# A change to a kernel

A Trainium2 kernel in raw Bass. Each change is traced through the code before it is run; then its result is given, and at the end why.

## The inputs

From the reference program:

~~~python
kernel_name = 'mk_adj_preln_d4_adj_r2_5a9217'
~~~

The reference program's inputs, by name, type and shape:

~~~text
x: float32 [2048, 128]
adj: float32 [2048, 2048]
L0_gnn_weight: float32 [128, 128]
L0_gnn_att_weight: float32 [4, 64]
L2_gnn_W: float32 [3, 128, 128]
L3_gnn_W: float32 [128, 128]
L3_gnn_a: float32 [1, 256]
~~~

## The kernel

This version passes the check below. Parts that the changes do not touch are left out, as marked.

~~~python
import math
import concourse.bass as bass
from concourse import mybir
from contextlib import ExitStack
F32 = mybir.dt.float32
F32R = mybir.dt.float32r
I32 = mybir.dt.int32
BF16 = mybir.dt.bfloat16
ALU = mybir.AluOpType
ACT = mybir.ActivationFunctionType
AX_X = mybir.AxisListType.X
P = 128
N = 2048
T = N // P
# ... lines 15 to 20 left out
GT = 4
NG = T // GT
# ... lines 23 to 34 left out
def gnn_stack(nc, x, adj, w0, att0, w2, w3, a3, out):
    ctx = ExitStack()
    with ctx:
# ... lines 38 to 196 left out
        proj_ready = sem("proj_ready")
# ... lines 198 to 202 left out
        bc_copied = sem("bc_copied")
# ... lines 204 to 232 left out
        exp3_ready = sem("exp3_ready")
# ... lines 234 to 289 left out
        def apart(engine):
            engine.sem_inc(passed, 1)
# ... lines 292 to 339 left out
        def _(sp):
# ... lines 341 to 350 left out
            for q in range(NG):
                ts = slice(GT * q, GT * q + GT)
                sp.wait_ge(x_final, q + 1)
                sp.dma_start(outT[:, ts, :], X[:, ts, :]).then_inc(stored, 16)
            sp.wait_ge(stored, 16 * NG)
        @block.gpsimd
        def _(pool):
            for free, count in CREDIT.items():
                pool.sem_inc(free, count)
# ... lines 360 to 369 left out
            def rstd_of(layer):
                for q in range(NG):
                    ts = slice(GT * q, GT * q + GT)
                    pool.wait_ge(var_ready, NG * layer + q + 1)
                    nc.gpsimd.tensor_tensor(rstd[:, ts], var[:, ts], power[:, ts], ALU.pow).then_inc(rstd_ready, 1)
# ... lines 375 to 382 left out
            rstd_of(0)
            pool.wait_ge(logits_ready, 1)
            pool.wait_ge(exp0_ready, 3)
            nc.gpsimd.affine_select(out=tri[:, :], in_=onesb[:, :], compare_op=ALU.is_ge, fill=0.0, base=0,
                                    pattern=[[1, P]], channel_multiplier=-1).then_inc(pieces0_ready, 1)
            count = 1
            for q in range(4):
                ts = slice(4 * q, 4 * q + 4)
                nc.gpsimd.tensor_tensor(rest0[:, :, 0:H * F1].rearrange("p t (h f) -> p t h f", f=F1), WH[:, ts, :, :],
                                        vcol[:, ts, :].unsqueeze(3).to_broadcast([P, 4, H, F1]),
                                        ALU.mult).then_inc(pieces0_ready, 1)
                nc.gpsimd.tensor_copy(rest0[:, :, H * F1:WC], WX[:, ts, H * F1:WC]).then_inc(pieces0_ready, 1)
                count += 2
                pool.wait_ge(pieces0_ready, count)
                for k, (dst, x0, x1) in enumerate((
                        (whp[:, ts, 0, :], rest0[:, :, :], None),
                        (rest0[:, :, :], rest0[:, :, :], whp[:, ts, 0, :]),
                        (whp[:, ts, 1, :], rest0[:, :, :], None),
                        (whp[:, ts, 2, :], rest0[:, :, :], whp[:, ts, 1, :]))):
                    if x1 is None:
                        step = nc.gpsimd.tensor_copy(dst, x0)
                    else:
                        step = nc.gpsimd.tensor_tensor(dst, x0, x1, ALU.subtract)
                    step.then_inc(pieces0_ready, 1)
                    count += 1
                    pool.wait_ge(pieces0_ready, count)
            def over_all():
                for n in range(16):
                    diagonal(diag[n % 2], c1col[:, n // 4, 4 * (n % 4):4 * (n % 4) + 4], n)
                pool.wait_ge(guard_ready, 5)
                pool.wait_ge(bc_copied, 16)
                with pool.Fori(0, 2) as g:
                    for e in range(2):
                        h = 2 * g + e
                        pool.wait_ge(oT_ready, 4 * g + 2 * e + 2)
                        nc.gpsimd.tensor_copy(whc[e][:, :, :], WH[:, :, bass.ds(h, 1), :].rearrange("p t o f -> p t (o f)")).then_inc(cur_ready, 1)
                        nc.gpsimd.tensor_copy(cc[e][:, :], c1col[:, bass.ds(h, 1), :].rearrange("p o t -> p (o t)")).then_inc(cur_ready, 1)
                        nc.gpsimd.tensor_copy(cc2[e][:, :], c2col[:, bass.ds(h, 1), :].rearrange("p o t -> p (o t)")).then_inc(cur_ready, 1)
                        for half in range(2):
                            for k in range(4):
                                col = (pmcol, p2col)[k // 2]
                                t0 = HT * half + 4 * (k % 2)
                                diagonal(diag[k % 2], col[:, bass.ds(h, 1), t0:t0 + 4].rearrange("p o t -> p (o t)"),
                                         16 + 16 * g + 8 * e + 4 * half + k)
                pool.wait_ge(bc_bank, 48)
            def row_diagonals(it, b):
                pool.wait_ge(rows_bank, it + 1)
                if not isinstance(it, int):
                    apart(pool)
                nc.gpsimd.tensor_tensor(rows[b % 2][:, :, :], ident[:, :].unsqueeze(1).to_broadcast([P, H, P]),
                                        qcol[:, bass.ds(it, 1), :].rearrange("p o h -> p (o h)").unsqueeze(2)
                                        .to_broadcast([P, H, P]), ALU.mult).then_inc(rows_ready, 1)
            def by_slots():
                row_diagonals(0, 0)
                row_diagonals(1, 1)
                with pool.Fori(1, HT) as g:
                    for k in range(2):
                        row_diagonals(2 * g + k, k)
                pool.sem_inc(diag_ready, 48)
            choose(pool, 0, by_slots, over_all)
            def rstd_group(layer, q):
                ts = slice(GT * q, GT * q + GT)
                pool.wait_ge(var_ready, NG * layer + q + 1)
                nc.gpsimd.tensor_tensor(rstd[:, ts], var[:, ts], power[:, ts], ALU.pow).then_inc(rstd_ready, 1)
            def even_tile(t, done):
                pool.wait_ge(mm_bank, done)
                nc.gpsimd.tensor_copy(Ar[t % 4][:, :, :], AT[:, :, t * P:t * P + P]).then_inc(ar_even, 1)
            rstd_of(1)
            rstd_of(2)
            for t in range(0, T, 2):
                even_tile(t, T + max(0, t - 3))
            for t in range(0, T, 2):
                even_tile(t, 2 * T + t - 3)
                if t % 4 == 2 and t >= 6:
                    rstd_group(3, t // 4 - 1)
            def t_diagonal(q):
                pool.wait_ge(exp3_ready, q + 1)
                diagonal(diag3[q % 2], t3[:, slice(GT * q, GT * q + GT)], 48 + q)
            t_diagonal(0)
            t_diagonal(1)
            rstd_group(3, NG - 1)
            t_diagonal(2)
            t_diagonal(3)
            def over_all3():
                n0 = 52
                pool.wait_ge(logits_ready, 2)
                pool.wait_ge(qt_ready, NG)
                pool.wait_ge(bc_bank, n0)
                pool.wait_ge(bc_copied, n0)
                for k in range(8):
                    diagonal(diag3[k % 2], (c3, r3)[k // 4][:, 4 * (k % 4):4 * (k % 4) + 4], n0 + k)
                pool.wait_ge(bc_bank, n0 + 8)
                pool.wait_ge(bc_copied, n0 + 8)
                def z_step(jt, s=None):
                    for q in range(2):
                        if s is not None:
                            pool.wait_ge(lo_ready, 2 * s + q + 1)
                            if not isinstance(s, int):
                                apart(pool)
                        nc.gpsimd.tensor_tensor(zb[q][:, :, :],
                                                cB3[:, bass.ds(jt * P, P)].unsqueeze(1).to_broadcast([P, HT, P]),
                                                r3[:, HT * q:HT * q + HT].unsqueeze(2).to_broadcast([P, HT, P]),
                                                ALU.add).then_inc(z_ready, 1)
                def lo_step(s, jt, b):
                    for q in range(2):
                        pool.wait_ge(den_ready, 2 * s + q + 1)
                        qs = slice(HT * q, HT * q + HT)
                        nc.gpsimd.tensor_tensor(den_lo[b][:, qs, :], zb[q][:, :, :], den_hi[b][:, qs, :].bitcast(F32),
                                                ALU.subtract).then_inc(lo_ready, 1)
                    if isinstance(jt, int) and jt == T - 1:
                        if s == T - 1:
                            z_step(0, s)
                    else:
                        z_step(jt + 1, s)
                def att_step(s, jt, b, half):
                    for c in range(2):
                        pool.wait_ge(rec_ready, 2 * s + c + 1)
                        nc.gpsimd.tensor_tensor(mx[c][:, :], dT[c][:, :], mx[c][:, :], ALU.mult).then_inc(att_ready, 1)
                z_step(0)
                steps(pool, lo_step, att_step)
                pool.wait_ge(u_bank, 4)
            def times_own(it, b, c):
                pool.wait_ge(own3_ready, it + 1)
                pool.wait_ge(y_ready, 4 * it + c + 1)
                own = dTc[b][:, 4 * c:4 * c + 4, :].rearrange("p j i -> p (j i)")
                nc.gpsimd.tensor_tensor(own, own, yc[b][c][:, :], ALU.mult).then_inc(yd_ready, 1)
            def tile3(it, b):
                times_own(it, b, 0)
                times_own(it, b, 1)
                times_own(it, b, 2)
                times_own(it, b, 3)
            def by_slots3():
                sweep(pool, tile3)
                pool.wait_ge(num3_bank, 4 * (T - 1) + 8)
            choose(pool, 3, by_slots3, over_all3)
            for t in range(0, T, 2):
                even_tile(t, 3 * T + max(0, t - 3))
        @block.scalar
        def _(act):
            act.dma_start(W0[:, :], w0).then_inc(w_loaded, 16)
            act.dma_start(attB[:, :, :].rearrange("p h f -> p (h f)"),
                          att0.rearrange("h f -> (h f)").partition_broadcast(P)).then_inc(w_loaded, 16)
            act.dma_start(W2[:, :, :], w2.rearrange("k o c -> o k c")).then_inc(w_loaded, 16)
            act.dma_start(W3[:, 0:D], w3).then_inc(w_loaded, 16)
            act.dma_start(a3B[:, :, :].rearrange("p k f -> p (k f)"),
                          a3.rearrange("o f -> (o f)").partition_broadcast(P)).then_inc(w_loaded, 16)
            def turn_h(dst, use):
                for q in range(4):
                    act.wait_ge(hT_banks, 4 * use + q + 1)
                    nc.scalar.copy(dst[:, q * BANK:(q + 1) * BANK], bank[q][:, :]).then_inc(hT_ready, 1)
            def convert(g, b):
                act.wait_ge(a_loaded[b], 16 * g + 16)
                nc.scalar.copy(A[:, bass.ds(2 * g + b, 1), :].rearrange("p o n -> p (o n)"), a32[b][:, :]).then_inc(a_ready, 1)
            for it in range(4):
                convert(it // 2, it % 2)
            turn_h(hT0, 0)
            with act.Fori(2, 4) as g:
                for b in range(2):
                    convert(g, b)
            act.wait_ge(guard_ready, 1)
            nc.scalar.activation(qcol[:, :, :], qcol[:, :, :], ACT.Exp, scale=-0.8).then_inc(exp0_ready, 1)
# ... lines 544 to 549 left out
            def over_all():
                for n in range(16):
                    act.wait_ge(bc_bank, n + 1)
                    nc.scalar.copy(cB[n // 4][:, (n % 4) * BANK:(n % 4 + 1) * BANK], bank[4 + n % 2][:, :]).then_inc(bc_copied, 1)
                with act.Fori(0, 2) as g:
                    for e in range(2):
                        for half in range(2):
                            u = 4 * g + 2 * e + half
                            for k in range(4):
# ... lines 559 to 561 left out
                                nc.scalar.copy((pmB, p2B)[k // 2][:, lo:lo + BANK], bank[4 + k % 2][:, :]).then_inc(bc_copied, 1)
                            act.wait_ge(bc_copied, 16 + 4 * u + 4)
                            act.wait_ge(cur_ready, 6 * g + 3 * e + 3)
                            hs = slice(HALF * half, HALF * half + HALF)
# ... lines 566 to 589 left out
            def by_slots():
                rounds(act, slot_copies, previous_output)
                copy_output(T - 1)
                act.sem_inc(bc_copied, 48)
# ... lines 594 to 639 left out
            def projected2(q):
                for t in range(GT * q, GT * q + GT):
                    act.wait_ge(proj_banks, 4 + t + 1)
                    nc.scalar.copy(ys[:, t, :], bank[4 + t % 4][:, 0:3 * D]).then_inc(proj_ready, 1)
            def projected3(q):
                act.wait_ge(proj_banks, 4 + T + 2 * q + 1)
                nc.scalar.copy(XW[:, GT * q:GT * q + 3, :].rearrange("p t f -> p (t f)"), bank[4][:, 0:3 * (D + 2)])
                nc.scalar.copy(XW[:, GT * q + 3, :], bank[7][:, 0:D + 2]).then_inc(proj_ready, 1)
                act.wait_ge(proj_ready, 4 + T + q + 1)
                ts = slice(GT * q, GT * q + GT)
                nc.scalar.activation(q3[:, ts].unsqueeze(2), XW[:, ts, D:D + 1], ACT.Exp, scale=0.99).then_inc(q3_ready, 1)
                act.wait_ge(proj_banks, 4 + T + 2 * q + 2)
                js = slice(q * BANK, q * BANK + BANK)
# ... lines 653 to 663 left out
            for q in range(NG):
                act.wait_ge(bc_bank, 48 + q + 1)
                nc.scalar.copy(tB3[:, q * BANK:q * BANK + BANK], bank[6 - 4 * (q % 2)][:, :]).then_inc(bc_copied, 1)
            def broadcast_copies(n0):
                act.wait_ge(bc_copied, n0)
                for k in range(8):
                    act.wait_ge(bc_bank, n0 + k + 1)
                    nc.scalar.copy((cB3, rB3)[k // 4][:, (k % 4) * BANK:(k % 4 + 1) * BANK], bank[4 + k % 2][:, :]).then_inc(bc_copied, 1)
                act.wait_ge(bc_copied, n0 + 8)
# ... lines 673 to 733 left out
        def _(pe):
# ... lines 735 to 740 left out
            def broadcast(dg, n, b):
                pe.wait_ge(diag_ready, n + 1)
                if not isinstance(n, int) or n >= 2:
                    pe.wait_ge(bc_copied, n - 1)
# ... lines 745 to 758 left out
            pe.wait_ge(proj_ready, 4)
# ... lines 760 to 857 left out
            def by_slots():
                pe.wait_ge(pieces0_ready, 25)
                broadcast_rows(0, 0)
                gather(0, 0)
                rounds(pe, prepare, slot_output)
                pe.sem_inc(bc_bank, 48)
            choose(pe, 0, by_slots, over_all)
            def product(adjacency, pieces, number, columns, turn=None, project=None):
                pe.wait_ge(pieces_ready, NG * number + NG)
                for q in range(NG):
                    with pe.Fori(0, GT // 2) as g:
                        for b in range(2):
                            pe.wait_ge(mm_copied, T * number + GT * q + 2 * g + b + 1)
                            for kt in range(T):
                                last = nc.tensor.matmul(bank[b][:, 0:columns],
                                                        adjacency[:, kt, bass.ds((GT * q + 2 * g + b) * P, P)],
                                                        pieces[:, kt, 0:columns], start=kt == 0, stop=kt == T - 1)
                            last.then_inc(mm_bank, 1)
                    if turn is not None and q >= 1:
                        turn(q - 1)
                    if turn is not None and q >= 2:
                        project(q - 2)
                if turn is not None:
                    project(NG - 2)
                    turn(NG - 1)
                    project(NG - 1)
            def wide_product(pieces, number, turn=None, project=None):
                pe.wait_ge(pieces_ready, NG * number + NG)
                for q in range(NG):
                    for k in range(GT):
                        t = GT * q + k
                        pe.wait_ge((ar_even, ar_odd)[t % 2], HT * (number - 1) + t // 2 + 1)
                        pe.wait_ge(mm_copied, T * number + t + 1)
                        for kt in range(T):
                            last = nc.tensor.matmul(bank[t % 2][:, 0:2 * D], Ar[t % 4][:, kt, :], pieces[:, kt, :],
                                                    start=kt == 0, stop=kt == T - 1)
                        last.then_inc(mm_bank, 1)
                    if turn is not None and q >= 1:
                        turn(q - 1)
                    if turn is not None and q >= 2:
                        project(q - 2)
                if turn is not None:
                    project(NG - 2)
                    turn(NG - 1)
                    project(NG - 1)
            def turn_group(layer, use):
                def run(q):
                    pe.wait_ge(h_ready, NG * layer + q + 1)
                    if q >= 2:
                        pe.wait_ge(hT_ready, 4 * use + q - 1)
                    for k in range(GT):
                        last = nc.tensor.transpose(bank[2 + q % 2][:, P * k:P * k + P], (h2, h3)[use - 1][q % 2][:, k, :], ident[:, :])
                    last.then_inc(hT_banks, 1)
                return run
            def project2(q):
                pe.wait_ge(hT_ready, 4 + q + 1)
                for t in range(GT * q, GT * q + GT):
                    if t >= 4:
                        pe.wait_ge(proj_ready, 4 + t - 3)
                    k = t % GT
                    nc.tensor.matmul(bank[4 + t % 4][:, 0:3 * D], hTs[q % 2][:, P * k:P * k + P],
                                     W2[:, :, :].rearrange("p k o -> p (k o)"), start=True, stop=True).then_inc(proj_banks, 1)
            def project3(q):
                pe.wait_ge(hT_ready, 8 + q + 1)
                pe.wait_ge(proj_ready, 4 + T + q)
                for k in range(GT):
                    last = nc.tensor.matmul(bank[4 + 3 * (k // 3)][:, (D + 2) * (k % 3):(D + 2) * (k % 3) + D + 2],
                                            hTs3[q % 2][:, P * k:P * k + P], W3[:, :], start=True, stop=True)
                last.then_inc(proj_banks, 1)
                pe.wait_ge(qt_ready, q)
                nc.tensor.matmul(bank[5][:, :], a3B[:, 0, :], hTs3[q % 2][:, :], start=True, stop=True).then_inc(proj_banks, 1)
            product(A, pcs, 0, PC, turn_group(2, 1), project2)
            wide_product(pcs2, 1)
            pe.wait_ge(proj_ready, 4 + T)
            pe.wait_ge(w3_ready, 1)
            wide_product(pcs1, 2, turn_group(3, 2), project3)
# ... lines 934 to 948 stand in the diff
                for c in range(4):
                    last = nc.tensor.matmul(bank[4 + c][:, :], zeros[:, :], zeros[:, 0:1].to_broadcast([P, BANK]),
                                            start=True, stop=False)
                def num_step(s, jt, b):
                    pe.wait_ge(lo_ready, 2 * s + 2)
                    pe.wait_ge(num_free, 2 * s + 2)
                    for kt in range(T):
                        if isinstance(s, int) and s % T == 0:
                            pe.wait_ge(atr_ready, s + kt + 1)
                        for part, den in enumerate((den_hi, den_lo)):
                            for c in range(2):
                                last = nc.tensor.matmul(bank[2 * b + c][:, :], den[b][:, kt, :],
                                                        ATr[:, kt, BANK * c:BANK * c + BANK],
                                                        start=kt == 0 and part == 0, stop=kt == T - 1 and part == 1)
                                if kt == T - 1 and part == 1:
                                    last.then_inc(num_bank, 1)
                def u_step(s, jt, b, half):
                    pe.wait_ge(xw_cur, s + 1)
                    for c in range(2):
                        pe.wait_ge(att_ready, 2 * s + c + 3)
                        last = nc.tensor.matmul(bank[4 + 2 * half + c][:, :], xwc[b][:, :], mx[c][:, :], start=False,
                                                stop=False)
                    last.then_inc(att_free, 1)
                steps(pe, num_step, u_step)
                for c in range(4):
                    nc.tensor.matmul(bank[4 + c][:, :], zeros[:, :], zeros[:, 0:1].to_broadcast([P, BANK]),
                                     start=False, stop=True).then_inc(u_bank, 1)
                pe.wait_ge(num_free, 4 * T + 4)
                for t in range(T):
                    pe.wait_ge(uT_ready, t // 4 + 1)
                    last = nc.tensor.transpose(bank[t // 4][:, P * (t % 4):P * (t % 4) + P], uT[:, P * t:P * t + P],
                                               ident[:, :])
                    if t % 4 == 3:
                        last.then_inc(u_turned, 1)
            def gather3(it, b):
                pe.wait_ge(g3_ready, it + 1)
                pe.wait_ge(e3_copied, it + 1)
                pe.wait_ge(at3_ready, it + 1)
                for c, (first, end) in enumerate(CHUNKS):
                    for jt in range(first, end):
                        nc.tensor.matmul(bank[4 + b][:, P * c:P * c + P], G3[b][:, jt, :],
                                         AT[:, jt, bass.ds(it * P, P)], start=jt == first, stop=jt == end - 1 and c > 0)
                    if c == 0:
                        nc.tensor.matmul(bank[4 + b][:, 0:P], Eb[:, bass.ds(it, 1), :].rearrange("p o s -> p (o s)"),
                                         identb[:, :], start=False, stop=True)
                    for jt in range(first, end):
                        last = nc.tensor.matmul(bank[4 + b][:, P * NC + 6 * c:P * NC + 6 * c + 6], G3[b][:, jt, :],
                                                rp[:, jt, :, :].rearrange("p w k -> p (w k)"),
                                                start=jt == first, stop=jt == end - 1)
                last.then_inc(g3_used, 1)
            def num3(it, b, c):
                pe.wait_ge(denc_ready, 3 * it + 3)
                pe.wait_ge(at3_ready, it + 3)
                pe.wait_ge(t_ready, 4 * it + c + 1)
                for k in range(4):
                    j0 = P * (4 * c + k)
                    for part in range(NC):
                        last = nc.tensor.matmul(bank[c][:, P * k:P * k + P], denc[b][:, part, j0:j0 + P],
                                                ATc3[b][:, part, :], start=part == 0, stop=part == NC - 1)
                last.then_inc(num3_bank, 1)
            def u3(it, b, c):
                pe.wait_ge(att3_ready, 4 * it + c + 9)
                if c == 0:
                    pe.wait_ge(un3_kept, it + 1)
                for k in range(4):
                    last = nc.tensor.matmul(bank[6 + b][:, 0:D], yc[b][c][:, P * k:P * k + P], XW[:, 4 * c + k, 0:D],
                                            start=c == 0 and k == 0, stop=c == 3 and k == 3)
                last.then_inc(att3_used, 1)
            def tile3(it, b):
                for c in range(4):
                    num3(it, b, c)
                    if within(it, -1):
                        u3(it - 1, 1 - b, c)
                if within(it, 2):
                    gather3(it + 2, b)
# ... lines 1024 to 1030 stand in the diff
            choose(pe, 3, by_slots3, over_all3)
            wide_product(pcs3, 3)
        @block.vector
        def _(dve):
            done = [0]
            def then(instruction):
                done[0] += 1
                instruction.then_inc(vec, 1)
                dve.wait_ge(vec, done[0])
            def counted(by_slots, over_all):
                before, after = done[0], []
                def run(part):
                    done[0] = before
                    part()
                    after.append(done[0])
                    if done[0] < after[0]:
                        dve.sem_inc(vec, after[0] - done[0])
                    done[0] = after[0]
                return lambda: run(by_slots), lambda: run(over_all)
            def group(q):
                return slice(GT * q, GT * q + GT)
            def moments(q):
                for t in range(GT * q, GT * q + GT):
                    last = nc.vector.bn_stats(stats[:, t, :], X[:, t, :])
                then(last)
                for t in range(GT * q, GT * q + GT):
                    last = nc.vector.bn_aggr(mv[:, t, :], stats[:, t, :])
                then(last)
                nc.vector.tensor_scalar(var[:, group(q)], mv[:, group(q), 1:2].rearrange("p t o -> p (t o)"), EPS, None,
                                        ALU.add).then_inc(var_ready, 1)
            def normal(layer, q, dst):
                dve.wait_ge(rstd_ready, NG * layer + q + 1)
                for t in range(GT * q, GT * q + GT):
                    last = nc.vector.tensor_scalar(dst[:, t, :], X[:, t, :], mv[:, t, 0:1], rstd[:, t:t + 1],
                                                   ALU.subtract, ALU.mult)
                then(last)
                then(nc.vector.tensor_scalar(dst[:, group(q), :], dst[:, group(q), :], 0.0, None, ALU.max))
                dve.sem_inc(h_ready, 1)
            def split(src, dst, q, tmp):
                d = dst[:, group(q), :]
                then(nc.vector.tensor_copy(d[:, :, 0:D], src))
                then(nc.vector.tensor_tensor(tmp[:, :, :], src, d[:, :, 0:D], ALU.subtract))
                then(nc.vector.tensor_copy(d[:, :, D:2 * D], tmp[:, :, :]))
                then(nc.vector.tensor_tensor(d[:, :, 2 * D:3 * D], tmp[:, :, :], d[:, :, D:2 * D], ALU.subtract))
                dve.sem_inc(pieces_ready, 1)
            def split_wide(src, dst, q):
                hi = dst[:, group(q), 0:D]
                then(nc.vector.tensor_copy(hi, src))
                then(nc.vector.tensor_tensor(dst[:, group(q), D:2 * D], src, hi.bitcast(F32), ALU.subtract))
                dve.sem_inc(pieces_ready, 1)
            def join_wide(src, q, dst):
                then(nc.vector.tensor_tensor(dst[:, :, :], src[q % 2][:, :, D:2 * D], src[q % 2][:, :, 0:D], ALU.add))
                dve.sem_inc(acc_used, 1)
            def normal_group(layer, use, q, ring):
                dve.wait_ge(rstd_ready, NG * layer + q + 1)
                dve.wait_ge(hT_banks, 4 * use + max(0, q - 1))
                h = ring[q % 2]
                for k in range(GT):
                    t = GT * q + k
                    last = nc.vector.tensor_scalar(h[:, k, :], X[:, t, :], mv[:, t, 0:1], rstd[:, t:t + 1],
                                                   ALU.subtract, ALU.mult)
                then(last)
                then(nc.vector.tensor_scalar(h[:, :, :], h[:, :, :], 0.0, None, ALU.max))
                dve.sem_inc(h_ready, 1)
            def join(src, number, q, dst):
                a = src[q % 2]
                then(nc.vector.tensor_tensor(dst[:, :, :], a[:, :, 2 * D:3 * D], a[:, :, D:2 * D], ALU.add))
                then(nc.vector.tensor_tensor(dst[:, :, :], dst[:, :, :], a[:, :, 0:D], ALU.add))
                dve.sem_inc(acc_used, 1)
            dve.wait_ge(x_loaded, 16)
            for q in range(NG):
                moments(q)
            for q in range(NG):
                normal(0, q, h0)
            dve.wait_ge(w2T_banks, 1)
# ... lines 1106 to 1112 left out
            for q in range(4):
                dve.wait_ge(proj_banks, q + 1)
                nc.vector.tensor_copy(WH[:, 4 * q:4 * q + 4, :, 0:F],
                                      bank[4 + q][:, :].rearrange("p (t h f) -> p t h f", t=4, h=H)).then_inc(proj_ready, 1)
            dve.wait_ge(proj_ready, 4)
# ... lines 1118 to 1123 left out
            dve.sem_inc(logits_ready, 1)
# ... lines 1125 to 1146 left out
            dve.sem_inc(guard_ready, 1)
# ... lines 1148 to 1165 left out
            dve.sem_inc(over_ready, 1)
# ... lines 1167 to 1182 left out
            def over_all():
                dve.wait_ge(exp0_ready, 3)
                then(nc.vector.tensor_scalar(cmin[:, :], cmin[:, :], 1.0, None, ALU.subtract))
                for h in range(H):
                    dve.wait_ge(bc_copied, 4 * h + 4)
# ... lines 1188 to 1207 left out
                with dve.Fori(0, 2) as g:
                    for e in range(2):
                        for half in range(2):
                            u = 4 * g + 2 * e + half
                            for jt in range(T):
# ... lines 1213 to 1221 left out
                                dve.sem_inc(uv_free, 1)
# ... lines 1223 to 1239 left out
                dve.wait_ge(w_copied, it + 3)
                dve.wait_ge(e_copied, it + 3)
                dve.wait_ge(rows_bank, it + 3)
                dve.wait_ge(pc_used, it + 1)
                for c in range(NC):
                    for h in range(H):
                        last = nc.vector.scalar_tensor_tensor(
                            zc[b][:, c, h, :], bank[4 + 2 * (b % 2)][:, P * h:P * h + P],
                            wc[b][:, c, H * F1 + h:H * F1 + h + 1], ATc[b % 2][:, c, :], ALU.max, ALU.mult)
                last.then_inc(pc_ready, 1)
            def by_slots():
                one_hot(0, 0)
                rounds(dve, next_one_hot, slot_weights)
                dve.wait_ge(oc_copied, T)
                finish(Oc)
            choose(dve, 0, *counted(by_slots, over_all))
            for q in range(NG):
                moments(q)
            then(nc.vector.memset(pcs[:, :, 3 * D:PW], 1.0))
            for q in range(NG):
                dve.wait_ge(rstd_ready, NG + q + 1)
                nc.vector.scalar_tensor_tensor(var[:, group(q)].unsqueeze(2), mv[:, group(q), 0:1], -1.0,
                                               rstd[:, group(q)].unsqueeze(2), ALU.mult, ALU.mult).then_inc(shift_ready, 1)
                dve.sem_inc(h_ready, 1)
            for q in range(NG):
                dve.wait_ge(h1_ready, q + 1)
                split(h1[:, group(q), :], pcs, q, rest)
            def layer1(q):
                dve.wait_ge(mm_copied, GT * q + GT + 2)
                gq = group(q)
                dg = accs[q % 2][:, :, 3 * D:PC].rearrange("p t o -> p (t o)")
                then(nc.vector.tensor_scalar(inv[:, gq], dg, 0.0, None, ALU.is_equal))
                then(nc.vector.tensor_tensor(deg[:, gq], dg, inv[:, gq], ALU.add))
                then(nc.vector.reciprocal(deg[:, gq], deg[:, gq]))
                then(nc.vector.tensor_scalar(inv[:, gq], dg, 0.0, None, ALU.not_equal))
                then(nc.vector.tensor_tensor(inv[:, gq], inv[:, gq], deg[:, gq], ALU.mult))
                join(accs, 0, q, sg)
                then(nc.vector.tensor_tensor(sg[:, :, :], sg[:, :, :], inv[:, gq].unsqueeze(2).to_broadcast([P, GT, D]),
                                             ALU.mult))
                then(nc.vector.tensor_tensor(X[:, gq, :], X[:, gq, :], sg[:, :, :], ALU.add))
                moments(q)
                normal_group(2, 1, q, h2)
            def first_pieces(q):
                dve.wait_ge(proj_ready, 4 + GT * q + GT)
                split_wide(ys[:, group(q), 2 * D:3 * D], pcs2, q)
            for q in range(NG):
                layer1(q)
                if q >= 2:
                    first_pieces(q - 2)
            for q in range(NG - 2, NG):
                first_pieces(q)
            for q in range(NG):
                dve.wait_ge(mm_copied, T + GT * q + GT + 2)
                join_wide(accs, q, sg)
                then(nc.vector.scalar_tensor_tensor(sg[:, :, :], sg[:, :, :], 2.0, ys[:, group(q), D:2 * D], ALU.mult,
                                                    ALU.add))
                split_wide(sg[:, :, :], pcs1, q)
            def layer2(q):
                dve.wait_ge(mm_copied, 2 * T + GT * q + GT + 2)
                join_wide(accs2, q, sg3)
                then(nc.vector.tensor_tensor(sg3[:, :, :], sg3[:, :, :], ys[:, group(q), 0:D], ALU.add))
                then(nc.vector.tensor_tensor(X[:, group(q), :], X[:, group(q), :], sg3[:, :, :], ALU.add))
                moments(q)
                normal_group(3, 2, q, h3)
            def one_hot3(it, b):
                dve.wait_ge(g3_used, it + 1)
                if not isinstance(it, int):
                    apart(dve)
                nc.vector.tensor_tensor(G3[b][:, :, :], iota[:, :].unsqueeze(1).to_broadcast([P, T, P]),
                                        slotb[:, bass.ds(it, 1), :].rearrange("p o j -> p (o j)").unsqueeze(2)
                                        .to_broadcast([P, T, P]), ALU.is_equal).then_inc(g3_ready, 1)
            one_hot3(0, 0)
            one_hot3(1, 1)
            nc.vector.memset(Eb[:, :, :], 0.0).then_inc(rp_ready, 1)
            nc.vector.tensor_copy(last3[:, :, 0:1], zeros[:, 0:NC].unsqueeze(2)).then_inc(rp_ready, 1)
# ... lines 1315 to 1327 stand in the diff
                                                        ALU.add, ALU.mult))
# ... lines 1329 to 1342 stand in the diff
            nc.vector.tensor_scalar(over3[:, :], over3[:, :], 100.0, over[:, 0:1], ALU.is_gt, ALU.max).then_inc(over_ready, 1)
# ... lines 1344 to 1352 stand in the diff
            nc.vector.tensor_tensor(rest2[:, :, :], ul3[:, :, :], rp[:, :, :, 0], ALU.subtract).then_inc(rp_ready, 1)
            dve.wait_ge(rp_ready, 7)
            nc.vector.tensor_copy(rp[:, :, :, 1], rest2[:, :, :]).then_inc(rp_ready, 1)
            dve.wait_ge(rp_ready, 8)
            nc.vector.tensor_tensor(rest2[:, :, :], rest2[:, :, :], rp[:, :, :, 1], ALU.subtract).then_inc(rp_ready, 1)
            dve.wait_ge(rp_ready, 9)
            nc.vector.tensor_copy(rp[:, :, :, 2], rest2[:, :, :]).then_inc(rp_ready, 1)
            def over_all3():
                def narrow(half, tiles):
                    for kt in tiles:
                        nc.vector.tensor_copy(ATr[:, kt, :], AT[:, kt, HALF * half:HALF * half + HALF]).then_inc(atr_ready, 1)
                narrow(0, range(T))
                def leaky_step(s, jt, b):
                    for q in range(2):
                        dve.wait_ge(z_ready, 2 * s + q + 1)
                        nc.vector.scalar_tensor_tensor(zb[q][:, :, :], zb[q][:, :, :], 0.01, zb[q][:, :, :], ALU.mult,
                                                       ALU.max).then_inc(leaky_ready, 1)
                def rec_step(s, jt, b, half):
                    dve.wait_ge(att_free, s + 2)
                    for c in range(2):
                        dve.wait_ge(num_bank, 2 * s + c + 5)
                        nc.vector.tensor_scalar(mx[c][:, :], bank[2 * b + c][:, :], TINY, None, ALU.max).then_inc(rec_seq, 1)
                        dve.wait_ge(dT_ready, 2 * s + c + 1)
                        nc.vector.tensor_tensor(dT[c][:, :], dT[c][:, :], dv[c][:, :], ALU.max).then_inc(dmax, 1)
                        dve.wait_ge(dmax, 2 * s + c + 1)
                        nc.vector.scalar_tensor_tensor(dT[c][:, :], bank[2 * b + c][:, :], 0.0, dT[c][:, :],
                                                       ALU.not_equal, ALU.mult).then_inc(num_free, 1)
                        dve.wait_ge(rec_seq, 2 * s + c + 1)
                        dve.wait_ge(num_free, 2 * s + c + 5)
                        nc.vector.reciprocal(mx[c][:, :], mx[c][:, :]).then_inc(rec_ready, 1)
                def second_half():
                    dve.wait_ge(num_bank, 2 * T + 4)
                    narrow(1, range(T))
                steps(dve, leaky_step, rec_step, second_half)
                dve.wait_ge(un_ready, 4)
                for q in range(NG - 1):
                    split_wide(Un[:, group(q), :], pcs3, q)
            def edges3(it, b):
                dve.wait_ge(g3_used, it + 3)
                dve.wait_ge(at3_ready, it + 3)
                pieces = bank[4 + b][:, NC * P:NC * P + 6 * NC].rearrange("p (c w k) -> p c w k", w=2, k=3)
                ul = rc[b][:, :, :].unsqueeze(3)
                if within(it, -2):
                    dve.wait_ge(denc_ready, 3 * it - 3)
                nc.vector.tensor_tensor(ul, last3[:, :, :].unsqueeze(3), pieces[:, :, :, 2:3], ALU.add).then_inc(rc_seq, 1)
                dve.wait_ge(rc_seq, 3 * it + 1)
                nc.vector.tensor_tensor(ul, ul, pieces[:, :, :, 1:2], ALU.add).then_inc(rc_seq, 1)
                dve.wait_ge(rc_seq, 3 * it + 2)
                nc.vector.tensor_tensor(ul, ul, pieces[:, :, :, 0:1], ALU.add).then_inc(rc_seq, 1)
                dve.wait_ge(rc_seq, 3 * it + 3)
                dve.sem_inc(e3_copied, 1)
            def den3(it, b, c):
                dve.wait_ge(rc_seq, 3 * it + 3)
                dve.wait_ge(num3_bank, 4 * it + 4)
                nc.vector.tensor_scalar(denc[b][:, c, :], qB3[:, :], rc[b][:, c, 0:1], rc[b][:, c, 1:2],
                                        ALU.mult, ALU.max).then_inc(denc_ready, 1)
            def own3(it, b):
                if within(it, -2):
                    dve.wait_ge(att3_ready, 4 * it + 4)
                if not isinstance(it, int):
                    apart(dve)
                nc.vector.tensor_tensor(dTc[b][:, :, :],
                                        tB3[:, bass.ds(it * P, P)].unsqueeze(1).to_broadcast([P, T, P]),
                                        q3[:, :].unsqueeze(2).to_broadcast([P, T, P]), ALU.max).then_inc(own3_ready, 1)
            def times_y(it, b, c):
                n = 4 * it + c
                dve.wait_ge(y_ready, n + 1)
                dve.wait_ge(att3_ready, n + 7)
                nc.vector.tensor_tensor(tc[c % 2][:, :], bank[c][:, :], yc[b][c][:, :], ALU.mult).then_inc(t_ready, 1)
            def refine(it, b, c):
                n = 4 * it + c
                dve.wait_ge(yd_ready, n + 1)
                dve.wait_ge(t_ready, n + 5)
                nc.vector.scalar_tensor_tensor(yc[b][c][:, :], tc[c % 2][:, :], 2.0,
                                               dTc[b][:, 4 * c:4 * c + 4, :].rearrange("p j i -> p (j i)"),
                                               ALU.subtract, ALU.mult).then_inc(att3_ready, 1)
            def tile3(it, b):
                if within(it, 2):
                    one_hot3(it + 2, b)
                for c in range(4):
# ... lines 1433 to 1442 left out
                    if not within(it, 1) and c < NG - 1:
                        if c == 0:
                            dve.wait_ge(un3_kept, GT * (NG - 1) + 2)
                        split_wide(Un[:, group(c), :], pcs3, c)
                refine(it, b, 3)
            def by_slots3():
# ... lines 1449 to 1454 left out
                dve.wait_ge(bc_copied, 52)
# ... lines 1456 to 1460 left out
            split_wide(Un[:, group(NG - 1), :], pcs3, NG - 1)
            for q in range(NG):
                dve.wait_ge(mm_copied, 3 * T + GT * q + GT + 2)
                join_wide(accs3, q, s3)
                nc.vector.tensor_tensor(X[:, group(q), :], X[:, group(q), :], s3[:, :, :], ALU.add).then_inc(x_final, 1)
# ... lines 1466 to 1482 left out
~~~

## The check

Each version is built for the chip and then run in the instruction-level simulator with its race detector on. The run must end, and the outputs must be finite and agree with the reference within bounds. A version can fail by a data race, a semaphore race, a deadlock, NaN or inf, wrong values, a read of memory that it has not written, or a refusal by the build. The simulator fills memory that was never written with NaN and refuses most reads of bytes that still belong to an earlier tile.

## Change 1, to the kernel above

~~~diff
--- before.py
+++ after.py
@@ -934,15 +934,19 @@
             pe.wait_ge(proj_ready, 8 + T)
             pe.wait_ge(over_ready, 2)
             nc.tensor.matmul(bank[7][:, 0:1], ones[:, :], over3[:, :], start=True, stop=True).then_inc(over_bank, 1)
-            for q in range(NG):
+            def t_row(q):
                 pe.wait_ge(diag_ready, 48 + q + 1)
                 if q >= 2:
                     pe.wait_ge(bc_copied, 48 + q - 1)
                 nc.tensor.matmul(bank[6 - 4 * (q % 2)][:, :], ones[:, :], diag3[q % 2][:, :], start=True,
                                  stop=True).then_inc(bc_bank, 1)
+            t_row(0)
+            t_row(1)
             pe.wait_ge(qt_ready, NG)
-            pe.wait_ge(bc_copied, 52)
             def over_all3():
+                t_row(2)
+                t_row(3)
+                pe.wait_ge(bc_copied, 52)
                 for k in range(8):
                     broadcast(diag3, 52 + k, k % 2)
                 pe.wait_ge(bc_copied, 60)
@@ -1024,7 +1028,10 @@
             def by_slots3():
                 pe.wait_ge(rp_ready, 10)
                 gather3(0, 0)
+                t_row(2)
                 gather3(1, 1)
+                t_row(3)
+                pe.wait_ge(bc_copied, 52)
                 sweep(pe, tile3)
                 for c in range(4):
                     u3(T - 1, 1, c)
@@ -1315,13 +1322,15 @@
             nc.vector.tensor_copy(last3[:, :, 1:2], ident[:, P - 1:P].to_broadcast([P, NC]).unsqueeze(2)).then_inc(rp_ready, 1)
             dve.wait_ge(rp_ready, 3)
             nc.vector.tensor_scalar(Eb[:, :, P - 1:P], mk[:, :].unsqueeze(2), 1.0, None, ALU.add).then_inc(rp_ready, 1)
-            def exponentials(q):
-                dve.wait_ge(proj_ready, 4 + T + q + 1)
-                ts = group(q)
+            def scaled(q0, q1):
+                dve.wait_ge(proj_ready, 4 + T + q1)
+                ts = slice(GT * q0, GT * q1)
                 part = 1.0 / (1 << HALVINGS)
                 for k, f in enumerate((1.0, 0.01, -0.99)):
                     last = nc.vector.tensor_scalar(x3[:, ts, k:k + 1], XW[:, ts, D + 1:D + 2], f * part, None, ALU.mult)
                 then(last)
+            def exponentials(q0, q1):
+                ts = slice(GT * q0, GT * q1)
                 then(nc.vector.tensor_scalar(e3[:, ts, :], x3[:, ts, :], 1.0 / math.factorial(TAYLOR), None, ALU.mult))
                 for n in range(TAYLOR - 1, 0, -1):
                     then(nc.vector.scalar_tensor_tensor(e3[:, ts, :], e3[:, ts, :], 1.0 / math.factorial(n), x3[:, ts, :],
@@ -1329,14 +1338,11 @@
                 then(nc.vector.tensor_scalar(e3[:, ts, :], e3[:, ts, :], 1.0, None, ALU.add))
                 for _ in range(HALVINGS):
                     then(nc.vector.tensor_tensor(e3[:, ts, :], e3[:, ts, :], e3[:, ts, :], ALU.mult))
-                dve.sem_inc(exp3_ready, 1)
-            layer2(0)
-            layer2(1)
-            exponentials(0)
-            layer2(2)
-            exponentials(1)
-            layer2(3)
-            exponentials(2)
+                dve.sem_inc(exp3_ready, q1 - q0)
+            for q in range(NG):
+                layer2(q)
+            scaled(0, NG - 1)
+            exponentials(0, NG - 1)
             dve.wait_ge(proj_ready, 4 + T + NG)
             then(nc.vector.tensor_tensor(cr2[:, :, :], CR, CR, ALU.mult))
             then(nc.vector.tensor_reduce(over3[:, :], cr2[:, :, :].rearrange("p t k -> p (t k)"), AX_X, ALU.max))
@@ -1344,9 +1350,10 @@
             for col, k in ((c3, 0), (r3, 1)):
                 nc.vector.tensor_copy(col[:, :].unsqueeze(2), CR[:, :, k:k + 1])
             nc.vector.tensor_scalar(c3s[:, :].unsqueeze(2), CR[:, :, 0:1], 0.01, None, ALU.mult).then_inc(logits_ready, 1)
-            exponentials(3)
+            scaled(NG - 1, NG)
             dve.wait_ge(over_bank, 2)
             nc.vector.tensor_scalar(dense3[:, :], bank[7][:, 0:1], 0.0, None, ALU.is_gt).then_inc(choice, 1)
+            exponentials(NG - 1, NG)
             nc.vector.tensor_tensor(um3[:, :].unsqueeze(2), ul3[:, :, 0:1], mk[:, :].unsqueeze(2), ALU.mult).then_inc(rp_ready, 1)
             nc.vector.tensor_copy(rp[:, :, :, 0], ul3[:, :, :]).then_inc(rp_ready, 1)
             dve.wait_ge(rp_ready, 6)
~~~

### Trace

1. The hunks, in order.
 - PE, line 934: the loop over four row broadcasts becomes `t_row(q)`. Calls 0 and 1 stay before `pe.wait_ge(qt_ready, NG)`; calls 2 and 3 move into `over_all3`, with `wait_ge(bc_copied, 52)`. Touched: banks 6 and 2, `diag3`, `diag_ready`, `bc_copied`, `bc_bank`.
 - PE, `by_slots3`: `t_row(2)` goes after `gather3(0, 0)`, `t_row(3)` after `gather3(1, 1)`, then the wait for 52. Banks 4 and 5 are the gathers'.
 - DVE, line 1315: `exponentials(q)` is split into `scaled(q0, q1)` and `exponentials(q0, q1)`. Touched: `x3`, `e3`, `XW`, `proj_ready`, `vec`.
 - DVE, line 1329: `exp3_ready` rises by `q1 - q0`. The interleaving of `layer2` with exponentials becomes four `layer2` calls, then `scaled(0, 3)` and `exponentials(0, 3)`.
 - DVE, line 1344: `scaled(3, 4)` stands before the `over_bank` wait, `exponentials(3, 4)` after `choice`.
 - No hunk touches Pool or ScalarE. The first hunk starts at 934 on both sides, so Pool's code is as printed.

2. PE `t_row`. For q=0 the wait is `diag_ready` 49 and the bank is 6; for q=1, 50 and bank 2; for q=2, 51 plus `bc_copied` 49 and bank 6; for q=3, 52 plus `bc_copied` 50 and bank 2. Do the gathers share a bank with them? `gather3(0, 0)` writes `bank[4]` and `gather3(1, 1)` writes `bank[5]`. Banks 6 and 2 are separate, and the reuse of 6 and 2 is held by the two `bc_copied` waits, since ScalarE increments that count on the copy out of the bank. The bank question closes there.

3. ScalarE order against PE's branch. ScalarE runs `act.wait_ge(bc_bank, 48 + q + 1)` for q=0..3 outside a branch in the printed part. With PE's calls 2 and 3 inside the branch, ScalarE needs 51 and 52 while PE must first take the choice. The choice comes from DVE's `.then_inc(choice, 1)`, which follows `over_bank` 2, which PE gives before `t_row(0)`. That chain does not pass through ScalarE's third copy in the printed lines. In `by_slots3`, `gather3(0, 0)` stands before `t_row(2)` and waits `at3_ready` 1 and `e3_copied` 1; their first increments or credits are in lines left out, so that order cannot be settled here.

4. DVE arithmetic. `scaled(0, 3)` waits `proj_ready` 4 + 16 + 3 = 23, which is what `projected3(2)` gives (its increments run 21, 22, 23, 24 for q=0..3). `ts` is 0:12. `x3[:, ts, k:k + 1]` and `XW[:, ts, D + 1:D + 2]` both have 12 tiles, so the shapes agree. The three writes end with `then(last)`. The Trainium skill says a Vector read after a Vector write needs a semaphore, and that this queue is strict FIFO. The wait on the last instruction covers the two before it, and `exponentials` reads `x3` only afterwards. `scaled(3, 4)` waits 24, already met by the wait at `4 + T + NG`. `exponentials(3, 4)` works on 12:16, whose `x3` was completed under `then(last)`. These close.

5. Totals of `exp3_ready`. Before: 1, 2, 3, 4, one for each group. Now: 3 after the first call, 4 after the second. Pool waits `q + 1` for q=0..3, namely 1, 2, 3, 4. The totals agree; the time at which 1 and 2 are reached changed. Both are now reached only after `layer2(3)` has ended on DVE.

6. What does `layer2(3)` wait for? Its body is `dve.wait_ge(mm_copied, 2 * T + GT * q + GT + 2)`, `join_wide`, two additions, `moments(3)`, then `normal_group(3, 2, 3, h3)`. `moments(3)` ends with `.then_inc(var_ready, 1)`, the sixteenth such count (four for each of layers 0 to 3). `normal_group` starts with `dve.wait_ge(rstd_ready, NG * layer + q + 1)` = 4·3 + 3 + 1 = 16.

7. Who raises `rstd_ready` to 16? On Pool, `rstd_of(0)` gives 4, `rstd_of(1)` gives 8, `rstd_of(2)` gives 12. In the following even-tile loop, `if t % 4 == 2 and t >= 6` holds at t=6, 10 and 14, giving `rstd_group(3, 0)`, `(3, 1)` and `(3, 2)`: 13, 14, 15. The sixteenth is `rstd_group(3, NG - 1)`. Its place is:
 `t_diagonal(0)`, `t_diagonal(1)`, `rstd_group(3, NG - 1)`, `t_diagonal(2)`, `t_diagonal(3)`.

8. Can Pool get to that instruction? `t_diagonal(0)` begins with `pool.wait_ge(exp3_ready, 0 + 1)`. A wait on an engine's own instruction stream blocks what follows it there. So Pool needs `exp3_ready` ≥ 1 before it can issue the sixteenth `rstd`.
 In the old order DVE ran `layer2(0)`, `layer2(1)`, `exponentials(0)` (count 1), `layer2(2)`, `exponentials(1)` (count 2), then `layer2(3)`. Both diagonals were thus released before DVE asked for 16, and the placing of `rstd_group(3, NG - 1)` behind two diagonals matched it.
 In the new order DVE runs `layer2(0)` (needs 13), `layer2(1)` (14), `layer2(2)` (15), `layer2(3)` (16) with `exp3_ready` still at 0. DVE stands at 16 with the count 15; Pool stands at `exp3_ready` 1 with the count 0.

9. Could another increment break the cycle? The printed increment of `exp3_ready` is only `dve.sem_inc(exp3_ready, q1 - q0)`. Pool's start adds credits from `CREDIT`, whose entries are left out. A credit on `exp3_ready` would have let the old Pool read `t3` before its group was computed, so the waits 1..4 against four former increments imply a start of 0. Likewise `rstd_ready` matches sixteen groups with sixteen increments, with no spare. DVE's earlier waits for 13, 14 and 15 are consistent with that count.

10. Is the cycle conditional? Neither wait is in a branch: `choose(pool, 3, ...)` and DVE's choice for layer 3 both come later, and those for layer 0 have ended before. It is met on every input and schedule. The other engines then stall too: PE's `turn(3)` waits `h_ready` 16, `projected3(3)` never runs, and `t_row(0)` waits `diag_ready` 49 from the blocked Pool.

11. Weighing. Banks, shapes and totals of the moved pieces close; the gather order in `by_slots3` stays open on unseen lines but is later than the stall. Up to the stall, DVE's `layer2` calls run under the same waits as before, and the exponentials that moved have not started. The first fault is the certain cycle: DVE in `normal_group(3, 2, 3, h3)` waits for `rstd_ready` 16, and Pool in `t_diagonal(0)` waits for `exp3_ready` 1, each standing before the increment the other needs. The forecast is a deadlock.

Verdict before the run: it deadlocks (chance of passing: 2 in 100).

### Result

The version deadlocked.

~~~text
DeadlockException: Deadlock detected!
simulate(): machine quiescent with 5 timeline(s) still parked — deadlock:
  Core 0: DVE waits for PL, PL waits for DVE.
  The program has branches, so an instruction said to be still to come may never run.
  Core 0: DVE is stuck at I-10386 (EventSemaphore, just before kernel.py:1097): rstd_ready (Sem109) is 15 and must be >= 16. PL I-689 (TensorTensor, kernel.py:446) would add 1, but comes 4 instructions after I-683, where PL is stuck.
  Core 0: PL is stuck at I-683 (EventSemaphore, just before kernel.py:380): exp3_ready (Sem151) is 0 and must be >= 1. DVE I-10430 (EventSemaphore, just before kernel.py:1347) would add 3, but comes 25 instructions after I-10386, where DVE is stuck; 1 more instruction would add to it.
  Core 0: PE is stuck at I-6373 (EventSemaphore, just before kernel.py:909): h_ready (Sem107) is 15 and must be >= 16. DVE I-10394 (EventSemaphore, just before kernel.py:1330) would add 1, but comes 6 instructions after I-10386, where DVE is stuck.
  Core 0: ACT is stuck at I-2060 (EventSemaphore, just before kernel.py:638): hT_banks (Sem110) is 11 and must be >= 12. PE I-6377 (Matmult, kernel.py:909) would add 1, but comes 4 instructions after I-6373, where PE is stuck.
  Core 0: SP is stuck at I-261 (DMACopy, kernel.py:354): x_final (Sem201) is 0 and must be >= 1. DVE I-11236 (TensorTensor, kernel.py:1472) would add 1, but comes 455 instructions after I-10386, where DVE is stuck; 3 more instructions would add to it.
~~~

## Trying a fix

Steps 7 and 8 found this cycle: DVE's `rstd_ready` 15 of 16 is `normal_group(3, 2, 3, h3)`; Pool's `exp3_ready` 0 of 1 is `t_diagonal(0)`. Only Pool's order needs mending: `rstd_group(3, NG - 1)` must precede the diagonals. The PE, ACT and SP waits follow.

~~~diff
--- before.py
+++ after.py
@@ -459,7 +459,7 @@
                 pool.wait_ge(exp3_ready, q + 1)
                 diagonal(diag3[q % 2], t3[:, slice(GT * q, GT * q + GT)], 48 + q)
+            rstd_group(3, NG - 1)
             t_diagonal(0)
             t_diagonal(1)
-            rstd_group(3, NG - 1)
             t_diagonal(2)
             t_diagonal(3)
~~~

`rstd_group(3, NG - 1)` waits only for `var_ready` 16, which `moments(3)` gives before DVE asks for `rstd_ready` 16. All totals stay. DVE then reaches `exponentials(0, 3)` and releases Pool's first three diagonals. The remaining risk lies in `by_slots3`: `gather3` now precedes `t_row(2)`, and its first waits likely rest on credits, two each for `at3_ready` and `e3_copied`, in left-out lines. A hidden fault there is possible but less likely than a pass. Chance of passing: 86 in 100.

The patched version passed the check.

The run confirms that the cycle is gone and that no further fault showed in the simulator; the patched version was not run on a chip. The patch cures the fault. It adds no wait and gives up no part of the change: `exp3_ready` already rises only after `layer2(3)`. The forecast's credits for `at3_ready` and `e3_copied` were a guess at left-out lines, and the pass does not show their values. That `rstd_group(3, NG - 1)` must precede the diagonals holds only while DVE's new order is kept: running the exponentials of groups 0 and 1 ahead of `layer2(3)`, as before the change, would break this cycle too, but would take back part of the regrouping.

## Why change 1 failed

An engine cannot pass a wait in its own stream, so an increment that another engine needs must not stand behind a wait for something which that engine gives only later. The rule comes from the code. Before the change, `exponentials(0)` and `exponentials(1)` stood ahead of `layer2(3)` and protected the order of Pool's lines.

A chip would hang too: both waits sit in the engines' own streams, and the Trainium skill's page "Debugging Trainium Hangs" names unsatisfiable semaphore waits as a cause. Not run.

The trace in hindsight. The forecast was right. Step 8 decided it, on the count from step 7; step 6 supplied the wait. The message confirms step 9, which had argued from the old waits, with `CREDIT` left out, that `exp3_ready` starts with no credit. It also confirms the stalled `h_ready` wait of step 10; PE is parked there and never reaches the `diag_ready` wait of `t_row(0)` that step 10 lists after it. The doubt of step 3, whether `gather3(0, 0)` ahead of `t_row(2)` can stall on `at3_ready` or `e3_copied`, rested on left-out lines; the patched version keeps that order and passes, which clears it in the simulator only as far as the check takes that branch.

To carry over. When one engine's loop is regrouped so that a semaphore rises later, walk the consumer's stream from its first wait on that semaphore and check that nothing behind it is needed by the producer before the new increment; equal totals do not show this.
